# Reordered prologue (adjacency product ahead of scoring) and two elementwise steps moved from GPSIMD to the Vector engine

A Trainium2 kernel in raw Bass, reviewed for correctness before it was run.

## The reference

~~~python
import numpy as np
import jax
import jax.numpy as jnp
def _softmax(x, axis=-1):
    return jax.nn.softmax(x, axis=axis)
def _gelu(x):
    return jax.nn.gelu(x, approximate=True)
def _silu(x):
    return jax.nn.silu(x)
def _sigmoid(x):
    return jax.nn.sigmoid(x)
def _layernorm(x, axis=-1, eps=1e-05):
    m = jnp.mean(x, axis=axis, keepdims=True)
    v = jnp.var(x, axis=axis, keepdims=True)
    return (x - m) / jnp.sqrt(v + eps)
def _scatter_add(tgt, idx, src, axis=0):
    return tgt.at[idx].add(src)
def _segment_sum(src, seg, n):
    return jax.ops.segment_sum(src, seg, n)
kernel_name = 'mk_adj_resnorm_d1_adj_r2_9a4d7a'
def setup_inputs(seed: int=0):
    np.random.seed(seed)
    _w = jnp.asarray
    def _rec_inputs():
        import jax
        import jax.numpy as jnp
        _gk = jax.random.key(seed)
        x = -0.0005207 + 1.001 * jax.random.normal(jax.random.fold_in(_gk, 1), (8, 1024, 64), jnp.float32)
        _a = jax.random.bernoulli(jax.random.fold_in(_gk, 2), 0.0078125, (1024, 1024))
        _a = jnp.logical_or(_a, jnp.swapaxes(_a, -1, -2))
        _a = jnp.logical_or(_a, jnp.eye(1024, dtype=bool))
        _af = _a.astype(jnp.float32)
        _af = _af * jax.random.uniform(jax.random.fold_in(_gk, 3), (1024, 1024), jnp.float32, 0.05, 1)
        adj = _af
        return (x, adj)
    x, adj = _rec_inputs()
    def _L0_gnn_setup():
        import jax, jax.numpy as jnp
        import numpy as np
        B, N, C_IN, C_OUT = (16, 1024, 64, 64)
        key = jax.random.key(seed)
        ks = jax.random.split(key, 7)
        scale = 1.0 / np.sqrt(C_IN)
        return {'x': jax.random.normal(ks[0], (B, N, C_IN), dtype=jnp.float32), 'adj': jax.random.uniform(ks[1], (N, N), dtype=jnp.float32), 'Wq': jax.random.normal(ks[2], (C_OUT, C_IN), dtype=jnp.float32) * scale, 'bq': jax.random.normal(ks[3], (C_OUT,), dtype=jnp.float32) * scale, 'Wk': jax.random.normal(ks[4], (C_OUT, C_IN), dtype=jnp.float32) * scale, 'bk': jax.random.normal(ks[5], (C_OUT,), dtype=jnp.float32) * scale, 'Wv': jax.random.normal(ks[6], (C_OUT, C_IN), dtype=jnp.float32) * scale}
    _L0_gnn_all = _L0_gnn_setup()
    _L0_gnn_in = {k: v for k, v in _L0_gnn_all.items() if k in ('Wq', 'bq', 'Wk', 'bk', 'Wv')}
    del _L0_gnn_all
    return {'x': x, 'adj': adj, 'L0_gnn_Wq': _L0_gnn_in['Wq'], 'L0_gnn_bq': _L0_gnn_in['bq'], 'L0_gnn_Wk': _L0_gnn_in['Wk'], 'L0_gnn_bk': _L0_gnn_in['bk'], 'L0_gnn_Wv': _L0_gnn_in['Wv']}
def reference(x, adj, L0_gnn_Wq, L0_gnn_bq, L0_gnn_Wk, L0_gnn_bk, L0_gnn_Wv):
    import jax
    import jax.numpy as jnp
    def _L0_gnn_ref(x, adj, Wq, bq, Wk, bk, Wv):
        import jax, jax.numpy as jnp
        import numpy as np
        B, N, C_IN, C_OUT = (16, 1024, 64, 64)
        Q = jnp.einsum('bnc,oc->bno', x, Wq) + bq
        K = jnp.einsum('bnc,oc->bno', x, Wk) + bk
        V = jnp.einsum('bnc,oc->bno', x, Wv)
        score = jnp.einsum('bnc,bmc->bnm', Q, K)
        score = jax.nn.softmax(score, axis=1)
        score = jnp.einsum('bnm,mc->bnc', score, adj)
        out = jnp.einsum('bnm,bmc->bnc', score, V)
        return out
    x = _layernorm(x + _L0_gnn_ref(x, adj, L0_gnn_Wq, L0_gnn_bq, L0_gnn_Wk, L0_gnn_bk, L0_gnn_Wv), axis=-1)
    return x
_drawn_inputs = setup_inputs
def setup_inputs(seed=0):
    import zlib
    import numpy as np
    out = dict(_drawn_inputs(seed))
    spreads = {}
    factors = {}
    for name, (base, spread) in spreads.items():
        noise = np.random.default_rng([zlib.crc32(name.encode()), seed]).standard_normal(out[name].shape)
        drawn = base * np.exp(spread * noise) if base else spread * noise
        out[name] = jnp.asarray(drawn.astype(out[name].dtype))
    for name, factor in factors.items():
        out[name] = (out[name] * factor).astype(out[name].dtype)
    return out
~~~

## The kernel before

This version passed the check below.

~~~python
from contextlib import ExitStack
import concourse.bass as bass
from concourse import mybir
F32 = mybir.dt.float32
F32R = mybir.dt.float32r
ALU = mybir.AluOpType
ACT = mybir.ActivationFunctionType
AX_X = mybir.AxisListType.X
B, N, C = 8, 1024, 64
P = 128
NCH = N // P
BANK = 512
HALVES = N // BANK
STEPS = NCH // 2
EPS = 1e-5
SCORE_BUFS = 2
Y_BANKS = 2
RAW_ADJ = 2
ADJ_BUFS = 2
HEAD = 2
LOOPED = B - HEAD - 2
LAST = B - 1
HALF_K = NCH // HALVES
def bits(ap):
    return ap.bitcast(F32)
def gnn_resnorm_kernel(nc: bass.Bass, xT, xn, adjT, w_all, out):
    ctx = ExitStack()
    with ctx:
        def sb(name, shape, dt=F32):
            return ctx.enter_context(nc.sbuf_tensor(name, shape, dt))
        def pb(name, shape):
            return ctx.enter_context(nc.psum_tensor(name, shape, F32))
        def sem(name):
            return ctx.enter_context(nc.semaphore(name))
        weights = sb("weights", [P, 2 * P + 1])
        w_raw = weights[:, 0:P]
        wv = weights[:, P:2 * P]
        bias = weights[:, 2 * P:2 * P + 1]
        w_high = sb("w_high", [P, P], F32R)
        w_low = sb("w_low", [P, P], F32R)
        x_raw = sb("x_raw", [P, N])
        x_split = sb("x_split", [P, N], F32R)
        q_high = sb("q_high", [P, 2, N], F32R)
        q_low = sb("q_low", [P, 2, N], F32R)
        k_split = sb("k_split", [P, 2, N], F32R)
        x_nodes = sb("x_nodes", [P, NCH, B * C])
        xn_high = sb("xn_high", [P, NCH, B * C], F32R)
        xn_low = sb("xn_low", [P, NCH, B * C], F32R)
        adj_raw = sb("adj_raw", [P, RAW_ADJ, NCH * P])
        adj_high = sb("adj_high", [P, ADJ_BUFS, NCH * P], F32R)
        adj_low = sb("adj_low", [P, ADJ_BUFS, NCH * P], F32R)
        ax = sb("ax", [P, NCH, B * C])
        ax_scaled = sb("ax_scaled", [P, 2, NCH, C])
        probs = sb("probs", [P, 2, NCH, N])
        neg_max = sb("neg_max", [P, 2, NCH])
        sums = sb("sums", [P, 2, NCH])
        recip = sb("recip", [P, 2, NCH])
        agg = sb("agg", [P, N])
        y = sb("y", [P, NCH, C])
        cent = sb("cent", [P, NCH, C])
        normed = sb("normed", [P, NCH, C])
        stats = sb("stats", [P, NCH, 6])
        moments = sb("moments", [P, NCH, 2])
        var_eps = sb("var_eps", [P, NCH])
        rstd = sb("rstd", [P, NCH])
        neg_half = sb("neg_half", [P, NCH])
        start_mark = sb("start_mark", [P, 16])
        scores = [pb(f"scores{i}", [P, N]) for i in range(SCORE_BUFS)]
        acc = pb("acc", [P, N])
        misc = pb("misc", [P, N])
        xn_split = [sem(f"xn_split{i}") for i in range(4)]
        last_aggregated = [sem(f"last_aggregated{i}") for i in range(HALVES)]
        last_copied = [sem(f"last_copied{i}") for i in range(HALVES)]
        last_mixed = [sem(f"last_mixed{i}") for i in range(HALVES)]
        last_added = [sem(f"last_added{i}") for i in range(HALVES)]
        last_stats = [sem(f"last_stats{i}") for i in range(HALVES)]
        last_moments = [sem(f"last_moments{i}") for i in range(HALVES)]
        last_var = [sem(f"last_var{i}") for i in range(HALVES)]
        last_deviation = [sem(f"last_deviation{i}") for i in range(HALVES)]
        last_rstd = [sem(f"last_rstd{i}") for i in range(HALVES)]
        last_centered = [sem(f"last_centered{i}") for i in range(HALVES)]
        last_normalized = [sem(f"last_normalized{i}") for i in range(HALVES)]
        w_landed = sem("w_landed")
        x_landed = sem("x_landed")
        xn_landed = [sem(f"xn_landed{i}") for i in range(4)]
        adj_landed = [sem(f"adj_landed{i}") for i in range(RAW_ADJ)]
        q_doubled = [sem(f"q_doubled{i}") for i in range(2)]
        out_stored = sem("out_stored")
        projected = sem("projected")
        scores_ready = sem("scores_ready")
        ax_ready = sem("ax_ready")
        aggregated = sem("aggregated")
        mixed = sem("mixed")
        w_rounded = sem("w_rounded")
        x_rounded = sem("x_rounded")
        xn_rounded = [sem(f"xn_rounded{i}") for i in range(4)]
        adj_rounded = sem("adj_rounded")
        q_rounded = sem("q_rounded")
        k_rounded = sem("k_rounded")
        exp_done = sem("exp_done")
        agg_copied = sem("agg_copied")
        w_split = sem("w_split")
        q_split = sem("q_split")
        k_split_done = sem("k_split_done")
        max_done = sem("max_done")
        ax_copied = sem("ax_copied")
        recip_done = sem("recip_done")
        residual_added = sem("residual_added")
        stats_done = sem("stats_done")
        moments_done = sem("moments_done")
        var_done = sem("var_done")
        rstd_done = sem("rstd_done")
        constant_set = sem("constant_set")
        x_split_done = sem("x_split_done")
        adj_split = sem("adj_split")
        ax_divided = sem("ax_divided")
        centered = sem("centered")
        normalized = sem("normalized")
        XN_PARTS = len(xn_landed)
        XN_K = NCH // XN_PARTS
        FROM_ONE = (k_split_done, residual_added, agg_copied, scores_ready, mixed, centered,
                    aggregated, normalized, out_stored)
        def after(count):
            return count + 1
        def exp_count(batch, chunks):
            return batch * NCH + (chunks + SCORE_BUFS)
        def ax_count(group):
            return group + (1 + Y_BANKS)
        def half_k(h):
            return slice(h * HALF_K, (h + 1) * HALF_K)
        block = ctx.enter_context(nc.Block())
        @block.sync
        def _(sp):
            def load_x(batch):
                for half in range(2):
                    sp.dma_start(x_raw[half * C:(half + 1) * C, :], xT[batch]).then_inc(x_landed, 16)
            def load_adj(j):
                if j >= RAW_ADJ:
                    sp.wait_ge(adj_split, j - RAW_ADJ + 1)
                sp.dma_start(adj_raw[:, j % RAW_ADJ, :], adjT[j]).then_inc(adj_landed[j % RAW_ADJ], 16)
            load_x(0)
            for part in range(XN_PARTS):
                ks = slice(part * XN_K, (part + 1) * XN_K)
                sp.dma_start(x_nodes[:, ks, :], xn[:, ks, :]).then_inc(xn_landed[part], 16)
            def double_q(batch, par):
                sp.wait_ge(q_rounded, batch * HALVES + HALVES)
                sp.dma_start(bits(q_high[C:P, par, :]), bits(q_high[0:C, par, :])).then_inc(q_doubled[par], 16)
                sp.wait_ge(q_split, batch * HALVES + HALVES)
                sp.dma_start(bits(q_low[C:P, par, :]), bits(q_low[0:C, par, :])).then_inc(q_doubled[par], 16)
            load_adj(0)
            load_adj(1)
            double_q(0, 0)
            sp.wait_ge(x_split_done, 1)
            load_x(1)
            load_adj(2)
            sp.wait_ge(x_split_done, 2)
            load_x(2)
            double_q(1, 1)
            for j in range(3, 6):
                load_adj(j)
            sp.wait_ge(x_split_done, 3)
            load_x(3)
            load_adj(6)
            double_q(2, 0)
            load_adj(7)
            def store(b):
                sp.wait_ge(normalized, after(b + 1))
                sp.dma_start(out[b], normed[:, :, :]).then_inc(out_stored, 16)
            with sp.Fori(0, LOOPED // 2) as i:
                for par in range(2):
                    b = i * 2 + par
                    sp.wait_ge(x_split_done, b + HEAD + 2)
                    load_x(b + HEAD + 2)
                    double_q(b + HEAD + 1, 1 - par)
                    store(b)
            for b in range(LOOPED, LAST):
                if b + HEAD + 1 < B:
                    double_q(b + HEAD + 1, 1 - b % 2)
                store(b)
            for h in range(HALVES):
                sp.wait_ge(last_normalized[h], 1)
                sp.dma_start(out[LAST][:, h * HALF_K * C:(h + 1) * HALF_K * C],
                             normed[:, half_k(h), :]).then_inc(out_stored, 16)
            sp.wait_ge(out_stored, after(16 * (LAST + HALVES)))
        @block.tensor
        def _(pe):
            def project(batch):
                pe.wait_ge(x_split_done, batch + 1)
                pe.wait_ge(k_split_done, after(batch * HALVES))
                for h in range(HALVES):
                    cols = slice(h * BANK, (h + 1) * BANK)
                    nc.tensor.matmul(misc[:, cols], w_high[:, :], x_split[:, cols],
                                     start=True, stop=False)
                    nc.tensor.matmul(misc[:, cols], w_low[:, :], x_split[:, cols],
                                     start=False, stop=True).then_inc(projected, 1)
            def score(batch, par, u):
                if u == 0:
                    pe.wait_ge(q_doubled[par], (batch - par) * 16 + 32)
                    pe.wait_ge(k_split_done, after(batch * HALVES + HALVES))
                for s in range(2):
                    j = 2 * u + s
                    pe.wait_ge(exp_done, exp_count(batch, j + 1 - SCORE_BUFS))
                    for h in range(HALVES):
                        cols = slice(h * BANK, (h + 1) * BANK)
                        keys = k_split[:, par, j * P:(j + 1) * P]
                        nc.tensor.matmul(scores[s][:, cols], keys, q_high[:, par, cols],
                                         start=True, stop=False)
                        last = nc.tensor.matmul(scores[s][:, cols], keys, q_low[:, par, cols],
                                                start=False, stop=True)
                    last.then_inc(scores_ready, 1)
            def adj_times_x(group, u):
                pe.wait_ge(adj_split, group + 1)
                pe.wait_ge(ax_copied, group + 1)
                rows = acc[:, (u % Y_BANKS) * BANK:(u % Y_BANKS + 1) * BANK]
                a, b = adj_high[:, u % ADJ_BUFS, :], adj_low[:, u % ADJ_BUFS, :]
                for k in range(NCH):
                    if group == 0 and k % XN_K == 0:
                        pe.wait_ge(xn_split[k // XN_K], 1)
                    ms = slice(k * P, (k + 1) * P)
                    nc.tensor.matmul(rows, a[:, ms], xn_high[:, k, :], start=(k == 0), stop=False)
                    nc.tensor.matmul(rows, a[:, ms], xn_low[:, k, :], start=False, stop=False)
                    last = nc.tensor.matmul(rows, b[:, ms], xn_high[:, k, :], start=False,
                                            stop=(k == NCH - 1))
                last.then_inc(ax_ready, 1)
            def aggregate(b, par, u, into):
                if u == 0:
                    pe.wait_ge(ax_divided, b + 1)
                    pe.wait_ge(exp_done, exp_count(b, NCH))
                    if into is acc:
                        pe.wait_ge(agg_copied, after(b))
                for h in range(HALVES):
                    for s in range(2):
                        last = nc.tensor.matmul(
                            into[s * C:(s + 1) * C, h * BANK:(h + 1) * BANK],
                            ax_scaled[:, par, 2 * u + s, :],
                            probs[:, par, 2 * u + s, h * BANK:(h + 1) * BANK],
                            start=(u == 0), stop=(u == STEPS - 1))
                    if into is not acc and u == STEPS - 1:
                        last.then_inc(last_aggregated[h], 1)
                if into is acc:
                    last.then_inc(aggregated, 1)
            def mix(ks, done):
                for k in ks:
                    last = nc.tensor.matmul(misc[:, k * P:(k + 1) * P], agg[:, k * P:(k + 1) * P],
                                            wv, start=True, stop=True)
                last.then_inc(done, 1)
            pe.wait_ge(w_split, 1)
            project(0)
            score(0, 0, 0)
            for b in range(HEAD):
                for u in range(STEPS):
                    adj_times_x(b * STEPS + u, u)
                    if u == 0:
                        project(b + 1)
                    ahead = b * STEPS + u + 1
                    if ahead < HEAD * STEPS - 1:
                        score(ahead // STEPS, ahead // STEPS, ahead % STEPS)
            score(HEAD - 1, HEAD - 1, STEPS - 1)
            pe.wait_ge(ax_copied, ax_count(NCH - 1))
            def batch(b, par, scoring, projecting):
                for u in range(STEPS):
                    aggregate(b, par, u, acc)
                    if projecting and u == 0:
                        pe.wait_ge(residual_added, after(b))
                        project(b + HEAD + 1)
                    if scoring:
                        score(b + HEAD, par, u)
                if projecting:
                    pe.wait_ge(k_split_done, after((b + HEAD + 2) * HALVES))
                else:
                    pe.wait_ge(residual_added, after(b))
                pe.wait_ge(agg_copied, after(b + 1))
                mix(range(NCH), mixed)
            with pe.Fori(0, LOOPED // 2) as i:
                for par in range(2):
                    batch(i * 2 + par, par, True, True)
            for b in range(LOOPED, LAST - 1):
                batch(b, b % 2, b + HEAD < B, b + HEAD + 1 < B)
            for u in range(STEPS):
                aggregate(LAST - 1, (LAST - 1) % 2, u, acc)
            for u in range(STEPS):
                aggregate(LAST, LAST % 2, u, scores[0])
                if u == 1:
                    pe.wait_ge(residual_added, after(LAST - 1))
                    pe.wait_ge(agg_copied, after(LAST))
                    mix(range(NCH), mixed)
            pe.wait_ge(residual_added, after(LAST))
            for h in range(HALVES):
                pe.wait_ge(last_copied[h], 1)
                mix(range(h * HALF_K, (h + 1) * HALF_K), last_mixed[h])
        @block.scalar
        def _(act):
            act.dma_start(weights[:, :], w_all).then_inc(w_landed, 16)
            def round_x(batch):
                act.wait_ge(x_landed, batch * 32 + 32)
                if not isinstance(batch, int) or batch > 0:
                    act.wait_ge(projected, batch * HALVES)
                nc.scalar.activation(x_split[:, :], x_raw[:, :], ACT.Copy).then_inc(x_rounded, 1)
            def round_q(batch, par):
                for h in range(HALVES):
                    cols = slice(h * BANK, (h + 1) * BANK)
                    act.wait_ge(projected, batch * HALVES + (h + 1))
                    if not isinstance(batch, int) or batch > 1:
                        act.wait_ge(scores_ready, after((batch - 1) * NCH))
                    nc.scalar.activation(q_high[0:C, par, cols], misc[0:C, cols], ACT.Identity,
                                         bias=bias[0:C, :]).then_inc(q_rounded, 1)
            def round_k(batch, par):
                for h in range(HALVES):
                    cols = slice(h * BANK, (h + 1) * BANK)
                    act.wait_ge(projected, batch * HALVES + (h + 1))
                    nc.scalar.activation(k_split[C:P, par, cols], misc[C:P, cols], ACT.Identity,
                                         bias=bias[C:P, :]).then_inc(k_rounded, 1)
            def round_xn(part):
                act.wait_ge(xn_landed[part], 16)
                ks = slice(part * XN_K, (part + 1) * XN_K)
                nc.scalar.activation(xn_high[:, ks, :], x_nodes[:, ks, :], ACT.Copy).then_inc(xn_rounded[part], 1)
            def round_adj(group):
                act.wait_ge(adj_landed[group % RAW_ADJ], 16 * (group // RAW_ADJ + 1))
                act.wait_ge(ax_copied, group + 1)
                nc.scalar.activation(adj_high[:, group % ADJ_BUFS, :], adj_raw[:, group % RAW_ADJ, :],
                                     ACT.Copy).then_inc(adj_rounded, 1)
            def exps(batch, par, u, aggregating=None):
                if aggregating is not None:
                    act.wait_ge(aggregated, after(aggregating * STEPS + (u + 1)))
                for s in range(2):
                    j = 2 * u + s
                    act.wait_ge(max_done, batch * NCH + (j + 1))
                    nc.scalar.activation(probs[:, par, j, :], scores[s][:, :], ACT.Exp,
                                         bias=neg_max[:, par, j:j + 1],
                                         accum_out=sums[:, par, j:j + 1]).then_inc(exp_done, 1)
            act.wait_ge(w_landed, 16)
            nc.scalar.activation(w_high[:, :], w_raw, ACT.Copy).then_inc(w_rounded, 1)
            round_x(0)
            round_xn(0)
            round_q(0, 0)
            round_k(0, 0)
            round_xn(2)
            round_xn(3)
            round_adj(0)
            exps(0, 0, 0)
            round_adj(1)
            round_x(1)
            for b in range(HEAD):
                for u in range(STEPS):
                    if b * STEPS + u + 2 < NCH:
                        round_adj(b * STEPS + u + 2)
                    if u == 0:
                        round_q(b + 1, (b + 1) % 2)
                    if u == 1:
                        round_k(b + 1, (b + 1) % 2)
                    if u == 2:
                        round_x(b + 2)
                    ahead = b * STEPS + u + 1
                    if ahead < HEAD * STEPS - 1:
                        exps(ahead // STEPS, ahead // STEPS, ahead % STEPS)
            exps(HEAD - 1, HEAD - 1, STEPS - 1)
            def batch(b, par, scoring, projecting, splitting):
                for u in range(STEPS):
                    if u == STEPS - 1:
                        act.wait_ge(aggregated, after(b * STEPS + STEPS))
                        act.wait_ge(mixed, after(b))
                        nc.scalar.activation(agg[:, :], acc[:, :], ACT.Copy).then_inc(agg_copied, 1)
                    if projecting and u == 0:
                        round_q(b + HEAD + 1, 1 - par)
                    if projecting and u == 1:
                        round_k(b + HEAD + 1, 1 - par)
                    if splitting and u == 3:
                        round_x(b + HEAD + 2)
                    if scoring:
                        exps(b + HEAD, par, u, b)
            with act.Fori(0, LOOPED // 2) as i:
                for par in range(2):
                    batch(i * 2 + par, par, True, True, True)
            for b in range(LOOPED, LAST):
                batch(b, b % 2, b + HEAD < B, b + HEAD + 1 < B, b + HEAD + 2 < B)
            act.wait_ge(last_aggregated[0], 1)
            act.wait_ge(mixed, after(LAST))
            nc.scalar.activation(agg[:, 0:BANK], scores[0][:, 0:BANK], ACT.Copy).then_inc(last_copied[0], 1)
            for h in range(HALVES):
                act.wait_ge(last_var[h], 1)
                nc.scalar.activation(rstd[:, half_k(h)], var_eps[:, half_k(h)],
                                     ACT.Sqrt).then_inc(last_deviation[h], 1)
        @block.vector
        def _(dve):
            starts = [exp_done] * SCORE_BUFS + [ax_copied] * Y_BANKS + list(FROM_ONE)
            for n, semaphore in enumerate(starts):
                nc.vector.memset(start_mark[:, n:n + 1], 0.0).then_inc(semaphore, 1)
            def split_q(batch, par):
                for h in range(HALVES):
                    cols = slice(h * BANK, (h + 1) * BANK)
                    dve.wait_ge(q_rounded, batch * HALVES + (h + 1))
                    nc.vector.scalar_tensor_tensor(
                        out=q_low[0:C, par, cols], in0=misc[0:C, cols], scalar=bias[0:C, :],
                        in1=bits(q_high[0:C, par, cols]), op0=ALU.add, op1=ALU.subtract).then_inc(q_split, 1)
            def split_k(batch, par):
                for h in range(HALVES):
                    cols = slice(h * BANK, (h + 1) * BANK)
                    dve.wait_ge(k_rounded, batch * HALVES + (h + 1))
                    nc.vector.scalar_tensor_tensor(
                        out=k_split[0:C, par, cols], in0=misc[C:P, cols], scalar=bias[C:P, :],
                        in1=bits(k_split[C:P, par, cols]), op0=ALU.add, op1=ALU.subtract).then_inc(k_split_done, 1)
            def maxima(batch, par, u):
                for s in range(2):
                    j = 2 * u + s
                    dve.wait_ge(scores_ready, after(batch * NCH + (j + 1)))
                    nc.vector.tensor_reduce(neg_max[:, par, j:j + 1], scores[s][:, :], AX_X, ALU.max,
                                            negate=True).then_inc(max_done, 1)
            def reciprocals(batch, par):
                dve.wait_ge(exp_done, exp_count(batch, NCH))
                nc.vector.reciprocal(recip[:, par, :], sums[:, par, :]).then_inc(recip_done, 1)
            def residual_and_moments(b):
                dve.wait_ge(mixed, after(b + 1))
                dve.wait_ge(centered, after(b))
                nc.vector.tensor_tensor(y[:, :, :], misc[:, :].rearrange("p (k c) -> p k c", k=NCH)[:, :, 0:C],
                                        x_nodes[:, :, bass.ds(b * C, C)], ALU.add).then_inc(residual_added, 1)
                dve.wait_ge(residual_added, after(b + 1))
                for k in range(NCH):
                    last = nc.vector.bn_stats(stats[:, k, :], y[:, k, :])
                last.then_inc(stats_done, 1)
                dve.wait_ge(stats_done, b + 1)
                nc.vector.memset(start_mark[:, 0:1], 0.0)
                for k in range(NCH):
                    last = nc.vector.bn_aggr(moments[:, k, :], stats[:, k, :])
                last.then_inc(moments_done, 1)
                dve.wait_ge(moments_done, b + 1)
                dve.wait_ge(normalized, after(b))
                nc.vector.tensor_scalar(var_eps[:, :], moments[:, :, 1], EPS, None, ALU.add).then_inc(var_done, 1)
            def split_x(batch):
                dve.wait_ge(x_rounded, batch + 1)
                nc.vector.tensor_tensor(x_split[C:P, :], x_raw[C:P, :], bits(x_split[C:P, :]),
                                        ALU.subtract).then_inc(x_split_done, 1)
            def split_xn(part):
                ks = slice(part * XN_K, (part + 1) * XN_K)
                dve.wait_ge(xn_rounded[part], 1)
                nc.vector.tensor_tensor(xn_low[:, ks, :], x_nodes[:, ks, :], bits(xn_high[:, ks, :]),
                                        ALU.subtract).then_inc(xn_split[part], 1)
            dve.wait_ge(w_rounded, 1)
            nc.vector.tensor_tensor(w_low[:, :], w_raw, bits(w_high[:, :]), ALU.subtract).then_inc(w_split, 1)
            split_x(0)
            dve.wait_ge(xn_landed[1], 16)
            ks = slice(XN_K, 2 * XN_K)
            nc.vector.tensor_copy(xn_high[:, ks, :], x_nodes[:, ks, :]).then_inc(xn_rounded[1], 1)
            split_xn(1)
            split_q(0, 0)
            split_k(0, 0)
            split_xn(3)
            maxima(0, 0, 0)
            split_x(1)
            for b in range(HEAD):
                for u in range(STEPS):
                    group = b * STEPS + u
                    dve.wait_ge(ax_ready, group + 1)
                    nc.vector.tensor_copy(ax[:, group, :],
                                          acc[:, (u % Y_BANKS) * BANK:(u % Y_BANKS + 1) * BANK]).then_inc(ax_copied, 1)
                    ahead = group + 1
                    if ahead < HEAD * STEPS - 1:
                        maxima(ahead // STEPS, ahead // STEPS, ahead % STEPS)
                    if ahead == HEAD * STEPS - 1:
                        reciprocals(0, 0)
                    if u == 0:
                        split_q(b + 1, (b + 1) % 2)
                    if u == 1:
                        split_k(b + 1, (b + 1) % 2)
                    if u == 2:
                        split_x(b + 2)
            maxima(HEAD - 1, HEAD - 1, STEPS - 1)
            def batch(b, par, scoring, projecting, following):
                if following:
                    reciprocals(b + 1, 1 - par)
                for u in range(STEPS):
                    if scoring:
                        maxima(b + HEAD, par, u)
                    if projecting and u == 0:
                        split_q(b + HEAD + 1, 1 - par)
                    if projecting and u == 1:
                        split_k(b + HEAD + 1, 1 - par)
                residual_and_moments(b)
            with dve.Fori(0, LOOPED // 2) as i:
                for par in range(2):
                    batch(i * 2 + par, par, True, True, True)
            for b in range(LOOPED, LAST):
                batch(b, b % 2, b + HEAD < B, b + HEAD + 1 < B, b + 1 < B)
            dve.wait_ge(last_aggregated[1], 1)
            dve.wait_ge(mixed, after(LAST))
            nc.vector.tensor_copy(agg[:, BANK:N], scores[0][:, BANK:N]).then_inc(last_copied[1], 1)
            dve.wait_ge(centered, after(LAST))
            for h in range(HALVES):
                ks = half_k(h)
                dve.wait_ge(last_mixed[h], 1)
                nc.vector.tensor_tensor(y[:, ks, :], misc[:, :].rearrange("p (k c) -> p k c", k=NCH)[:, ks, 0:C],
                                        x_nodes[:, ks, LAST * C:B * C], ALU.add).then_inc(last_added[h], 1)
                dve.wait_ge(last_added[h], 1)
                for k in range(h * HALF_K, (h + 1) * HALF_K):
                    last = nc.vector.bn_stats(stats[:, k, :], y[:, k, :])
                last.then_inc(last_stats[h], 1)
                dve.wait_ge(last_stats[h], 1)
                for k in range(h * HALF_K, (h + 1) * HALF_K):
                    last = nc.vector.bn_aggr(moments[:, k, :], stats[:, k, :])
                last.then_inc(last_moments[h], 1)
                dve.wait_ge(last_moments[h], 1)
                dve.wait_ge(normalized, after(LAST))
                nc.vector.tensor_scalar(var_eps[:, ks], moments[:, ks, 1], EPS, None, ALU.add).then_inc(last_var[h], 1)
            dve.wait_ge(out_stored, after(16 * LAST))
            for h in range(HALVES):
                ks = half_k(h)
                dve.wait_ge(last_deviation[h], 1)
                nc.vector.reciprocal(recip[:, 0, ks], rstd[:, ks]).then_inc(last_rstd[h], 1)
                dve.wait_ge(last_rstd[h], 1)
                dve.wait_ge(last_centered[h], 1)
                nc.vector.tensor_tensor(normed[:, ks, :], cent[:, ks, :],
                                        recip[:, 0, ks].unsqueeze(2).broadcast_to([P, HALF_K, C]),
                                        ALU.mult).then_inc(last_normalized[h], 1)
        @block.gpsimd
        def _(pool):
            def split_x(batch):
                pool.wait_ge(x_rounded, batch + 1)
                nc.gpsimd.tensor_tensor(x_split[C:P, :], x_raw[C:P, :], bits(x_split[C:P, :]),
                                        ALU.subtract).then_inc(x_split_done, 1)
                pool.wait_ge(x_split_done, batch + 1)
            def divide_ax(b, par):
                pool.wait_ge(recip_done, b + 1)
                nc.gpsimd.tensor_tensor(ax_scaled[:, par, :, :], ax[:, :, bass.ds(b * C, C)],
                                        recip[:, par, :].unsqueeze(2).broadcast_to([P, NCH, C]),
                                        ALU.mult).then_inc(ax_divided, 1)
            def center(b):
                pool.wait_ge(moments_done, b + 1)
                pool.wait_ge(normalized, after(b))
                nc.gpsimd.tensor_tensor(cent[:, :, :], y[:, :, :],
                                        moments[:, :, 0:1].broadcast_to([P, NCH, C]),
                                        ALU.subtract).then_inc(centered, 1)
            def normalize(b):
                pool.wait_ge(var_done, b + 1)
                nc.gpsimd.tensor_tensor(rstd[:, :], var_eps[:, :], neg_half[:, :], ALU.pow).then_inc(rstd_done, 1)
                pool.wait_ge(rstd_done, b + 1)
                pool.wait_ge(centered, after(b + 1))
                pool.wait_ge(out_stored, after(b * 16))
                nc.gpsimd.tensor_tensor(normed[:, :, :], cent[:, :, :],
                                        rstd[:, :].unsqueeze(2).broadcast_to([P, NCH, C]),
                                        ALU.mult).then_inc(normalized, 1)
            nc.gpsimd.memset(neg_half[:, :], -0.5).then_inc(constant_set, 1)
            pool.wait_ge(constant_set, 1)
            for part in range(0, XN_PARTS, 2):
                pool.wait_ge(xn_rounded[part], 1)
                ks = slice(part * XN_K, (part + 1) * XN_K)
                nc.gpsimd.tensor_tensor(xn_low[:, ks, :], x_nodes[:, ks, :], bits(xn_high[:, ks, :]),
                                        ALU.subtract).then_inc(xn_split[part], 1)
            for j in range(NCH):
                pool.wait_ge(adj_rounded, j + 1)
                nc.gpsimd.tensor_tensor(adj_low[:, j % ADJ_BUFS, :], adj_raw[:, j % RAW_ADJ, :],
                                        bits(adj_high[:, j % ADJ_BUFS, :]), ALU.subtract).then_inc(adj_split, 1)
            pool.wait_ge(ax_copied, ax_count(NCH - 1))
            divide_ax(0, 0)
            def batch(b, par, splitting, following):
                if following:
                    pool.wait_ge(aggregated, after(b * STEPS))
                    divide_ax(b + 1, 1 - par)
                if splitting:
                    pool.wait_ge(ax_divided, b + 2)
                    split_x(b + HEAD + 2)
                center(b)
                normalize(b)
            with pool.Fori(0, LOOPED // 2) as i:
                for par in range(2):
                    batch(i * 2 + par, par, True, True)
            for b in range(LOOPED, LAST):
                batch(b, b % 2, b + HEAD + 2 < B, b + 1 < B)
            for h in range(HALVES):
                ks = half_k(h)
                pool.wait_ge(last_moments[h], 1)
                pool.wait_ge(normalized, after(LAST))
                nc.gpsimd.tensor_tensor(cent[:, ks, :], y[:, ks, :],
                                        moments[:, ks, 0:1].broadcast_to([P, HALF_K, C]),
                                        ALU.subtract).then_inc(last_centered[h], 1)
def kernel(x, adj, L0_gnn_Wq, L0_gnn_bq, L0_gnn_Wk, L0_gnn_bk, L0_gnn_Wv):
    import numpy as np
    import concourse.bacc as bacc
    from concourse.bass_utils import run_bass_kernel_spmd
    def laid(a):
        return np.ascontiguousarray(a)
    x, adj = np.asarray(x), np.asarray(adj)
    arrays = {
        "xT": laid(x.transpose(0, 2, 1)),
        "xn": laid(x.reshape(B, NCH, P, C).transpose(2, 1, 0, 3).reshape(P, NCH, B * C)),
        "adjT": laid(adj.reshape(NCH, P, NCH, P).transpose(0, 3, 2, 1).reshape(NCH, P, NCH * P)),
        "w_all": laid(np.hstack([
            np.tile(np.hstack([np.asarray(L0_gnn_Wq).T, np.asarray(L0_gnn_Wk).T]), (2, 1)),
            np.tile(np.asarray(L0_gnn_Wv).T, (2, 2)),
            np.hstack([np.asarray(L0_gnn_bq), np.asarray(L0_gnn_bk)]).reshape(P, 1)])),
    }
    nc = bacc.Bacc("TRN2", target_bir_lowering=False, num_devices=1)
    args = [nc.dram_tensor(name, a.shape, mybir.dt.from_np(a.dtype), kind="ExternalInput").ap()
            for name, a in arrays.items()]
    out = nc.dram_tensor("out", (B, P, NCH * C), F32, kind="ExternalOutput").ap()
    gnn_resnorm_kernel(nc, *args, out)
    r = run_bass_kernel_spmd(nc, [arrays], core_ids=[0])
    got = r.results[0]["out"]
    return laid(got.reshape(B, P, NCH, C).transpose(0, 2, 1, 3).reshape(B, N, C))
~~~

## The change

The change starts the adjacency product earlier. The first adjacency chunk is loaded right after x, rounded early, and its low part is computed on the Vector engine while GPSIMD is busy with node features. In the prologue each score step now follows the adjacency group of the same step rather than running one step ahead. For the last batch, the division of the adjacency product by the softmax sums also moves to the Vector engine, so that it need not queue behind GPSIMD's layernorm work.

~~~diff
--- before.py
+++ after.py
@@ -138,17 +138,17 @@
                 if j >= RAW_ADJ:
                     sp.wait_ge(adj_split, j - RAW_ADJ + 1)
                 sp.dma_start(adj_raw[:, j % RAW_ADJ, :], adjT[j]).then_inc(adj_landed[j % RAW_ADJ], 16)
             load_x(0)
+            load_adj(0)
             for part in range(XN_PARTS):
                 ks = slice(part * XN_K, (part + 1) * XN_K)
                 sp.dma_start(x_nodes[:, ks, :], xn[:, ks, :]).then_inc(xn_landed[part], 16)
             def double_q(batch, par):
                 sp.wait_ge(q_rounded, batch * HALVES + HALVES)
                 sp.dma_start(bits(q_high[C:P, par, :]), bits(q_high[0:C, par, :])).then_inc(q_doubled[par], 16)
                 sp.wait_ge(q_split, batch * HALVES + HALVES)
                 sp.dma_start(bits(q_low[C:P, par, :]), bits(q_low[0:C, par, :])).then_inc(q_doubled[par], 16)
-            load_adj(0)
             load_adj(1)
             double_q(0, 0)
             sp.wait_ge(x_split_done, 1)
             load_x(1)
@@ -245,18 +245,14 @@
                                             wv, start=True, stop=True)
                 last.then_inc(done, 1)
             pe.wait_ge(w_split, 1)
             project(0)
-            score(0, 0, 0)
             for b in range(HEAD):
                 for u in range(STEPS):
                     adj_times_x(b * STEPS + u, u)
                     if u == 0:
                         project(b + 1)
-                    ahead = b * STEPS + u + 1
-                    if ahead < HEAD * STEPS - 1:
-                        score(ahead // STEPS, ahead // STEPS, ahead % STEPS)
-            score(HEAD - 1, HEAD - 1, STEPS - 1)
+                    score(b, b, u)
             pe.wait_ge(ax_copied, ax_count(NCH - 1))
             def batch(b, par, scoring, projecting):
                 for u in range(STEPS):
                     aggregate(b, par, u, acc)
@@ -330,15 +326,14 @@
                                          accum_out=sums[:, par, j:j + 1]).then_inc(exp_done, 1)
             act.wait_ge(w_landed, 16)
             nc.scalar.activation(w_high[:, :], w_raw, ACT.Copy).then_inc(w_rounded, 1)
             round_x(0)
+            round_adj(0)
             round_xn(0)
             round_q(0, 0)
-            round_k(0, 0)
             round_xn(2)
             round_xn(3)
-            round_adj(0)
-            exps(0, 0, 0)
+            round_k(0, 0)
             round_adj(1)
             round_x(1)
             for b in range(HEAD):
                 for u in range(STEPS):
@@ -349,12 +344,9 @@
                     if u == 1:
                         round_k(b + 1, (b + 1) % 2)
                     if u == 2:
                         round_x(b + 2)
-                    ahead = b * STEPS + u + 1
-                    if ahead < HEAD * STEPS - 1:
-                        exps(ahead // STEPS, ahead // STEPS, ahead % STEPS)
-            exps(HEAD - 1, HEAD - 1, STEPS - 1)
+                    exps(b, b, u)
             def batch(b, par, scoring, projecting, splitting):
                 for u in range(STEPS):
                     if u == STEPS - 1:
                         act.wait_ge(aggregated, after(b * STEPS + STEPS))
@@ -436,38 +428,42 @@
                                         ALU.subtract).then_inc(xn_split[part], 1)
             dve.wait_ge(w_rounded, 1)
             nc.vector.tensor_tensor(w_low[:, :], w_raw, bits(w_high[:, :]), ALU.subtract).then_inc(w_split, 1)
             split_x(0)
+            dve.wait_ge(adj_rounded, 1)
+            nc.vector.tensor_tensor(adj_low[:, 0, :], adj_raw[:, 0, :], bits(adj_high[:, 0, :]),
+                                    ALU.subtract).then_inc(adj_split, 1)
             dve.wait_ge(xn_landed[1], 16)
             ks = slice(XN_K, 2 * XN_K)
             nc.vector.tensor_copy(xn_high[:, ks, :], x_nodes[:, ks, :]).then_inc(xn_rounded[1], 1)
             split_xn(1)
             split_q(0, 0)
+            split_xn(3)
             split_k(0, 0)
-            split_xn(3)
-            maxima(0, 0, 0)
             split_x(1)
             for b in range(HEAD):
                 for u in range(STEPS):
                     group = b * STEPS + u
                     dve.wait_ge(ax_ready, group + 1)
                     nc.vector.tensor_copy(ax[:, group, :],
                                           acc[:, (u % Y_BANKS) * BANK:(u % Y_BANKS + 1) * BANK]).then_inc(ax_copied, 1)
-                    ahead = group + 1
-                    if ahead < HEAD * STEPS - 1:
-                        maxima(ahead // STEPS, ahead // STEPS, ahead % STEPS)
-                    if ahead == HEAD * STEPS - 1:
-                        reciprocals(0, 0)
+                    maxima(b, b, u)
                     if u == 0:
                         split_q(b + 1, (b + 1) % 2)
                     if u == 1:
                         split_k(b + 1, (b + 1) % 2)
                     if u == 2:
                         split_x(b + 2)
-            maxima(HEAD - 1, HEAD - 1, STEPS - 1)
+            reciprocals(0, 0)
             def batch(b, par, scoring, projecting, following):
                 if following:
                     reciprocals(b + 1, 1 - par)
+                if isinstance(b, int) and b + 1 == LAST:
+                    dve.wait_ge(recip_done, LAST + 1)
+                    dve.wait_ge(aggregated, after((LAST - 1) * STEPS))
+                    nc.vector.tensor_tensor(ax_scaled[:, LAST % 2, :, :], ax[:, :, LAST * C:B * C],
+                                            recip[:, LAST % 2, :].unsqueeze(2).broadcast_to([P, NCH, C]),
+                                            ALU.mult).then_inc(ax_divided, 1)
                 for u in range(STEPS):
                     if scoring:
                         maxima(b + HEAD, par, u)
                     if projecting and u == 0:
@@ -543,9 +539,9 @@
                 pool.wait_ge(xn_rounded[part], 1)
                 ks = slice(part * XN_K, (part + 1) * XN_K)
                 nc.gpsimd.tensor_tensor(xn_low[:, ks, :], x_nodes[:, ks, :], bits(xn_high[:, ks, :]),
                                         ALU.subtract).then_inc(xn_split[part], 1)
-            for j in range(NCH):
+            for j in range(1, NCH):
                 pool.wait_ge(adj_rounded, j + 1)
                 nc.gpsimd.tensor_tensor(adj_low[:, j % ADJ_BUFS, :], adj_raw[:, j % RAW_ADJ, :],
                                         bits(adj_high[:, j % ADJ_BUFS, :]), ALU.subtract).then_inc(adj_split, 1)
             pool.wait_ge(ax_copied, ax_count(NCH - 1))
@@ -562,9 +558,9 @@
             with pool.Fori(0, LOOPED // 2) as i:
                 for par in range(2):
                     batch(i * 2 + par, par, True, True)
             for b in range(LOOPED, LAST):
-                batch(b, b % 2, b + HEAD + 2 < B, b + 1 < B)
+                batch(b, b % 2, b + HEAD + 2 < B, b + 1 < LAST)
             for h in range(HALVES):
                 ks = half_k(h)
                 pool.wait_ge(last_moments[h], 1)
                 pool.wait_ge(normalized, after(LAST))
~~~

## The check

The check is the build for the chip, then a run in the instruction-level simulator with its race detector on. The run must end, and the outputs must be finite and agree with the reference within bounds. The ways it can end:

A. it passes
B. a data race: two accesses to the same memory (SBUF, PSUM or DRAM) that nothing orders, a PSUM bank conflict among them
C. a semaphore race: a wait that different increments can meet, or an increment or clear that is not ordered with a wait and can change what the wait sees
D. deadlock or hang: instructions wait on each other for ever, whether the build finds the cycle, the simulator stops, or the run times out
E. NaN or inf turns up in an output or on the way
F. wrong values: finite, but they differ from the reference by more than the check allows
G. a read of memory that was never written or still holds another tile's data, or an access out of bounds
H. the build refuses the kernel: no space, an operand or instruction that the hardware rules do not allow, or a check of the builder such as low-precision accumulation
I. the chip stops the program with an error

## The review, before the run

**Prologue order and deadlock.** Traced for b=0..1, u=0..3.
- PE runs `adj_times_x(0)`, `project(1)`, `score(0,0,0)`. `project(1)` needs `x_split_done` 2, and DVE supplies it with `split_x(1)` before its loop. `score(0,0,0)` needs `q_doubled[0]` 32, and SP issues that in `double_q(0, 0)` before any later load.
- ACT's `round_adj(2)` needs `ax_copied` 3, the group-0 copy. DVE makes that copy before `maxima(0,0,0)`.
- SP's `load_adj(3)` sits behind `double_q(1, 1)`, which needs `split_q(1,1)` at DVE u=0. ACT first needs chunk 3 at u=1.
- `load_adj(6)` precedes `double_q(2, 0)`, and ACT rounds chunk 6 before `round_q(2,0)`. No cycle found.

**PSUM.**
- `scores[s]`: a rewrite waits for `exp_done`, and exps wait for `max_done`. Safe.
- `acc`: group u waits for `ax_copied` ≥ group+1, two groups back. PE and DVE are then on different banks.
- `misc`: `project` waits for `k_split_done` after both halves of the previous batch. DVE `split_q` and ACT `round_k` may share a bank, but they read different quadrants.

**Reuse of q and k.** `round_q(2,0)` waits for `scores_ready` 9, so batch 0 has finished scoring. `round_k(2,0)` follows it on ACT.

**`reciprocals(0, 0)`** now runs after the loop. `exp_done` 10 is reachable, and `divide_ax(0,0)` still waits for `recip_done` 1.

**`ax_scaled` for the last batch.** DVE waits for `aggregated` 25, so batch 5 has finished reading parity 1. It also waits for `recip_done` 8, its own eighth increment. `ax` is ordered through PE's `ax_copied` wait and `aggregated`. The `ax_divided` total is 7 from GPSIMD plus 1 from DVE, which matches the wait for 8. `isinstance(b, int)` keeps the branch out of the Fori body.

**Shapes, dtypes, numerics.** The operands are those of the moved GPSIMD operations, both inputs start at partition 0, and the arithmetic is the same.

**`adj_split`, least trusted.** It used to have one producer, GPSIMD, whose increments came in program order. Now DVE raises it for chunk 0, and GPSIMD raises it for chunks 1..7 through `for j in range(1, NCH)`.

PE's `pe.wait_ge(adj_split, group + 1)` at group 0 and SP's `load_adj(2)` both wait for 1. Each means "chunk 0 is split". That holds only if GPSIMD's first increment must come after DVE's.

GPSIMD's chunk 1 waits for `xn_rounded[0]`, `xn_rounded[2]` and `adj_rounded` 2, all from ACT. ACT's `round_adj(1)` waits for `adj_landed[1]` and `ax_copied` 2, and the initial memsets already give that 2. The ACT work before it waits for `projected` 2. PE produces that from `w_split`, `x_split_done` 1 and `k_split_done` 1, and DVE raises all of these before its new adjacency subtract.

So no chain runs from DVE's increment to GPSIMD's. If DVE were late, GPSIMD's chunk-1 increment would meet the wait for 1. PE would then read `adj_low[:, 0, :]` unwritten, and SP would overwrite `adj_raw[:, 0, :]` under DVE's read. By likely timing DVE comes first, so values should be right, but a race detector works from ordering.

**`ax_divided` has the same shape.** GPSIMD's seventh increment is `divide_ax(6)`, issued after `normalize(4)`. DVE's last division waits only for `recip_done` 8 and `aggregated` 25. Its latest knowledge of GPSIMD is `normalized` 6, which is `normalize(4)`, before `divide_ax(6)`. PE's wait for 7 in `aggregate(6)` could be met by DVE's increment.

**Contrast with the older handoffs.** `x_split_done` also moves from DVE to GPSIMD, but `load_x(4)` waits for `x_split_done` 4, which orders the two producers. `xn_split` has two producers but one semaphore per part. Neither protection exists for `adj_split` or `ax_divided`.

The remaining doubt is whether the detector judges the semaphore itself or only the data accesses under the order that happened.

A 0.19, B 0.09, C 0.66, D 0.02, E 0.005, F 0.01, G 0.01, H 0.01, I 0.005

Forecast: C

## The result

The version failed with a semaphore race.

~~~text
SemaphoreRace: Pool (I-1744) increments semaphore 166:adj_split from 1 to 2 and is not ordered after PE (I-180)'s wait for it >= 1, which can be met by DVE (I-1294) (incremented it to 1) and also by this update: on hardware the wait may pass after either.
~~~

## The repair

A later version passed the same check. Against the failing version:

~~~diff
--- before.py
+++ after.py
@@ -69,6 +69,8 @@
         acc = pb("acc", [P, N])
         misc = pb("misc", [P, N])
         xn_split = [sem(f"xn_split{i}") for i in range(4)]
+        first_adj_split = sem("first_adj_split")
+        last_divided = sem("last_divided")
         last_aggregated = [sem(f"last_aggregated{i}") for i in range(HALVES)]
         last_copied = [sem(f"last_copied{i}") for i in range(HALVES)]
         last_mixed = [sem(f"last_mixed{i}") for i in range(HALVES)]
@@ -135,8 +137,10 @@
                 for half in range(2):
                     sp.dma_start(x_raw[half * C:(half + 1) * C, :], xT[batch]).then_inc(x_landed, 16)
             def load_adj(j):
-                if j >= RAW_ADJ:
-                    sp.wait_ge(adj_split, j - RAW_ADJ + 1)
+                if j == RAW_ADJ:
+                    sp.wait_ge(first_adj_split, 1)
+                if j > RAW_ADJ:
+                    sp.wait_ge(adj_split, j - RAW_ADJ)
                 sp.dma_start(adj_raw[:, j % RAW_ADJ, :], adjT[j]).then_inc(adj_landed[j % RAW_ADJ], 16)
             load_x(0)
             load_adj(0)
@@ -209,7 +213,10 @@
                                                 start=False, stop=True)
                     last.then_inc(scores_ready, 1)
             def adj_times_x(group, u):
-                pe.wait_ge(adj_split, group + 1)
+                if group == 0:
+                    pe.wait_ge(first_adj_split, 1)
+                else:
+                    pe.wait_ge(adj_split, group)
                 pe.wait_ge(ax_copied, group + 1)
                 rows = acc[:, (u % Y_BANKS) * BANK:(u % Y_BANKS + 1) * BANK]
                 a, b = adj_high[:, u % ADJ_BUFS, :], adj_low[:, u % ADJ_BUFS, :]
@@ -224,7 +231,10 @@
                 last.then_inc(ax_ready, 1)
             def aggregate(b, par, u, into):
                 if u == 0:
-                    pe.wait_ge(ax_divided, b + 1)
+                    if into is acc:
+                        pe.wait_ge(ax_divided, b + 1)
+                    else:
+                        pe.wait_ge(last_divided, 1)
                     pe.wait_ge(exp_done, exp_count(b, NCH))
                     if into is acc:
                         pe.wait_ge(agg_copied, after(b))
@@ -431,7 +441,7 @@
             split_x(0)
             dve.wait_ge(adj_rounded, 1)
             nc.vector.tensor_tensor(adj_low[:, 0, :], adj_raw[:, 0, :], bits(adj_high[:, 0, :]),
-                                    ALU.subtract).then_inc(adj_split, 1)
+                                    ALU.subtract).then_inc(first_adj_split, 1)
             dve.wait_ge(xn_landed[1], 16)
             ks = slice(XN_K, 2 * XN_K)
             nc.vector.tensor_copy(xn_high[:, ks, :], x_nodes[:, ks, :]).then_inc(xn_rounded[1], 1)
@@ -462,7 +472,7 @@
                     dve.wait_ge(aggregated, after((LAST - 1) * STEPS))
                     nc.vector.tensor_tensor(ax_scaled[:, LAST % 2, :, :], ax[:, :, LAST * C:B * C],
                                             recip[:, LAST % 2, :].unsqueeze(2).broadcast_to([P, NCH, C]),
-                                            ALU.mult).then_inc(ax_divided, 1)
+                                            ALU.mult).then_inc(last_divided, 1)
                 for u in range(STEPS):
                     if scoring:
                         maxima(b + HEAD, par, u)
~~~

## Which parts matter

Each of these was run through the same check:

- only the part of the repair at lines 72 to 72 (from `last_aggregated = [sem(f"last_aggregated{i}") for i in range(HALVES)]`) of the failing version: failed with a semaphore race, as before
- the repair without its part at lines 138 to 139 (from `if j >= RAW_ADJ:`) of the failing version: passed the check
- the repair without its part at lines 212 to 212 (from `pe.wait_ge(adj_split, group + 1)`) of the failing version: failed with a data race ("RaceCondition: Single-core race (core 0) / READ(adj_low) without proper synchronization with prior op WRITE(adj_low) which is DVE instruction #16, but this READ is only synchronized with DVE instructions through #15. / Prior Instruction I-1294 : DVE TensorTensor wait:S[adj_rounded]>=1 out=[dt.float32r@adj_low_set:[[2048, 128], [1, 1024]]] in=[dt.float32@adj_raw_set:[[2048, 128], [1, 1024]], dt.float32@adj_high_set:[[2048, 128], [1, 1024]]] op=AluOpType.subtract  update:S[first_adj_split]++1")
- the repair without its part at lines 227 to 227 (from `pe.wait_ge(ax_divided, b + 1)`) of the failing version: deadlocked ("DeadlockException: Deadlock detected! / simulate(): machine quiescent with 5 timeline(s) still parked — deadlock: /   core 0 I-1268: parked on SemWait { wait: SyncWait { sync_type: semaphore, id: 106, ant_name: Some("last_aggregated0"), wait_mode: sem_ge_imm, wait_value: Some(1), wait_reg: None }, receive_overhead_ns: 4 }")
- the repair without its part at lines 434 to 434 (from `ALU.subtract).then_inc(adj_split, 1)`) of the failing version: deadlocked ("DeadlockException: Deadlock detected! / simulate(): machine quiescent with 23 timeline(s) still parked — deadlock: /   core 0 I-1312: parked on SemWait { wait: SyncWait { sync_type: semaphore, id: 141, ant_name: Some("ax_ready"), wait_mode: sem_ge_imm, wait_value: Some(1), wait_reg: None }, receive_overhead_ns: 7 }")
- the repair without its part at lines 465 to 465 (from `ALU.mult).then_inc(ax_divided, 1)`) of the failing version: failed with a semaphore race ("SemaphoreRace: DVE (I-1664) increments semaphore 169:ax_divided from 7 to 8 and is not ordered after PE (I-879)'s wait for it >= 7, which can be met by Pool (I-1853) (incremented it to 7) and also by this update: on hardware the wait may pass after either.")

## Why

**The fault.** The change gave one counting semaphore two producers. DVE now splits chunk 0 and ends with `.then_inc(adj_split, 1)`. GPSIMD runs `for j in range(1, NCH)` and raises the same `adj_split` for chunks 1 to 7. PE still runs `pe.wait_ge(adj_split, group + 1)`, so at group 0 it waits for 1 and takes that to mean that chunk 0 is ready.

With a single producer this was sound, because the first increment in program order was chunk 0. With two, a count of 1 says only that one of them has incremented.

**Why nothing orders them.** GPSIMD's chunk 1 needs `xn_rounded[0]`, `xn_rounded[2]` and `adj_rounded` 2, all from ACT. ACT's latest dependence on DVE before `round_adj(1)` is through `projected` 2, for which PE needs `w_split`, `x_split_done` 1 and the preset `k_split_done` 1. DVE raises all of these before its adjacency subtract. GPSIMD does not wait for PE's group 0 either.

In the simulated order DVE took the count to 1 and GPSIMD took it from 1 to 2. The tool objects that PE's wait for 1 could also have been met by GPSIMD's update.

The run without the repair's line 212 part confirms the missing chain. There only GPSIMD raises `adj_split`, and PE's read of `adj_low` "is only synchronized with DVE instructions through #15". Counting DVE's instructions gives 13 opening memsets, then `w_low`, then `split_x(0)` as #15, then the new subtract as #16.

**A second fault of the same kind** lay behind the first, in `ax_divided`. GPSIMD raises it 7 times (batches 0 to 6) and DVE once for batch 7. DVE's division waits for `aggregated` 25, which covers batches 0 to 5, but not for GPSIMD's division of batch 6. The run without the line 465 part reports exactly this: DVE's step from 7 to 8 against PE's wait for 7.

**What the repair does.** It gives each of the two moved DVE increments its own semaphore, `first_adj_split` and `last_divided`, and lowers the remaining waits on `adj_split` by one; the waits on `ax_divided` for batches 0 to 6 keep their counts. PE's group-0 wait for the split chunk can then be met only by DVE, and each later group g waits for `adj_split` g, which is GPSIMD's chunk g. This restores the meaning of every wait, so it cures the fault and does not merely quiet the check.

**Which parts matter.**
- The declaration alone changes nothing.
- Lines 212 and 434 are a pair. Without 434, `first_adj_split` is never raised. PE stands at group 0, ahead of its `ax_ready` increment, and DVE, further on in its own code, parks on `ax_ready` 1.
- Lines 227 and 465 are also a pair. Without 227, PE asks `ax_divided` for 8, and only 7 increments exist. PE stands before batch 7's first `aggregate` matmul, and the later wait on `last_aggregated0`, which is ACT's, is never met.
- Lines 138 to 139 are not needed: the repair without them passed. Their old form then waits for GPSIMD's chunk j-1 where chunk j-2 would do. `load_adj(2)` is already behind DVE's subtract, because `double_q(0, 0)` waits for `q_split` 2 and DVE raises that later in its queue.

The smallest repair shown is therefore everything except the SP part. The reordered scoring, exps and maxima, and the moved `reciprocals(0, 0)`, stay in the passing version, so the repair need not undo them. They are not wholly apart from the fault: the old ACT order had `exps(0, 0, 0)`, which waits for DVE's `maxima(0, 0, 0)`, ahead of `round_adj(1)`, and by the code that would have put GPSIMD's chunk 1 behind DVE's new subtract. No run tries that order with the new subtract.

**Not settled.** No run shows GPSIMD actually incrementing first, nor what the stricter SP wait costs in time.

## On a chip

The ordering is missing on the chip too: the Trainium skill's "The Big Picture" says that engines run in parallel and synchronise only through semaphores. By the code, if GPSIMD's increment came first, PE could read `adj_low[:, 0, :]` for k = 0 and 1 before DVE wrote it (from k = 2 the wait on `xn_split[1]` orders it), and if DVE's `ax_divided` increment came before GPSIMD's for batch 6, PE could read for batch 6 an `ax_scaled` slot still holding batch 4. In the simulated order the intended producer was first each time; no run on a chip is shown.

## The review in hindsight

The forecast was right. The step that decided it was to list what GPSIMD's chunk 1 waits for and follow each wait back to DVE, ending in "no chain runs from DVE's increment to GPSIMD's". The instruction numbers in the later data-race message agree with it. The second race, on `ax_divided`, was also named with the right counts, and the run without the line 465 part reports it.

One claim was wrong: "SP would overwrite `adj_raw[:, 0, :]` under DVE's read." SP reaches `load_adj(2)` only after `double_q(0, 0)`, whose `sp.wait_ge(q_split, batch * HALVES + HALVES)` needs DVE's `split_q(0, 0)`, which is queued after the subtract. That load was already ordered, and the repair without its SP part passed. The harm to PE was also left broader than it is, since the wait on `xn_split[1]` covers every k from 2 on.

## What to carry to other kernels

When one step of a counted series moves to another engine, look at every wait on its semaphore: which steps a count below the total stands for is fixed if each increment it leaves out is ordered after those it counts, or after the wait. Trace from the increment before the moved one to the moved one, and from the moved one to the increment after it; if either chain of waits is missing, give the moved step its own semaphore and renumber the waits on later steps. Change producer and waiter together, since the four runs that left one of PE's waits or one of DVE's increments in its old form ended in a deadlock or a race. After curing the first report, look for the same pattern elsewhere, because a second one may lie behind it.
